# A change to a kernel

A Trainium2 kernel in raw Bass. Each change is traced through the code before it is run; then its result is given, and at the end why.

## The inputs

From the reference program:

~~~python
kernel_name = 'mk_seq_postln_d1_jaxref_r4_2a5f77'
_drawn_inputs = setup_inputs
def setup_inputs(seed: int=0):
    np.random.seed(seed)
    _w = jnp.asarray
    def _L0_attn_setup():
        import jax, jax.numpy as jnp
        import numpy as np
        D_MODEL = 256
        N_HEADS = 16
        KV_HEADS = 4
        D_HEAD = D_MODEL // N_HEADS
        EPS = 1.1920929e-07
        def _rope_factor(n, d_head):
            i = jnp.arange(d_head)
            theta = jnp.power(10000.0, -2.0 * (i // 2).astype(jnp.float32) / d_head)
            pos = jnp.arange(n, dtype=jnp.float32)
            ang = pos[:, None] * theta[None, :]
            cos = jnp.cos(ang)
            sin = jnp.sin(ang) * jnp.where(jnp.arange(n) % 2 == 0, -1.0, 1.0)[:, None]
            return cos + sin
        key = jax.random.key(seed)
        ks = jax.random.split(key, 6)
        b, n = (2, 512)
        s = 1.0 / np.sqrt(D_MODEL)
        return {'x': jax.random.normal(ks[0], (b, n, D_MODEL), dtype=jnp.float32), 'w_q': jax.random.normal(ks[1], (D_MODEL, D_MODEL), dtype=jnp.float32) * s, 'w_k': jax.random.normal(ks[2], (D_MODEL, KV_HEADS * D_HEAD), dtype=jnp.float32) * s, 'w_v': jax.random.normal(ks[3], (D_MODEL, KV_HEADS * D_HEAD), dtype=jnp.float32) * s, 'w_o': jax.random.normal(ks[4], (D_MODEL, D_MODEL), dtype=jnp.float32) * s, 'norm_w': jnp.ones((D_MODEL,), dtype=jnp.float32)}
    _L0_attn_in = _L0_attn_setup()
    def _L0_ffn_setup():
        import jax, jax.numpy as jnp
        import numpy as np
        EPS = 1e-05
        key = jax.random.key(seed)
        kx, kw, kb = jax.random.split(key, 3)
        B, S, K, N = (8, 2048, 256, 256)
        x = jax.random.normal(kx, (B, S, K), dtype=jnp.float32)
        W = jax.random.normal(kw, (N, K), dtype=jnp.float32) * 0.02
        weight_scale = jnp.maximum(jnp.max(jnp.abs(W), axis=1, keepdims=True) / 127.0, EPS)
        weight_int8 = jnp.clip(jnp.round(W / weight_scale), -128, 127).astype(jnp.int8)
        bias = jax.random.normal(kb, (N,), dtype=jnp.float32) * 0.01
        return {'x': x, 'weight_int8': weight_int8, 'weight_scale': weight_scale, 'bias': bias}
    _L0_ffn_in = _L0_ffn_setup()
    _d = {'L0_attn_x': _L0_attn_in['x'], 'L0_attn_w_q': _L0_attn_in['w_q'], 'L0_attn_w_k': _L0_attn_in['w_k'], 'L0_attn_w_v': _L0_attn_in['w_v'], 'L0_attn_w_o': _L0_attn_in['w_o'], 'L0_attn_norm_w': _L0_attn_in['norm_w'], 'L0_ffn_weight_int8': _L0_ffn_in['weight_int8'], 'L0_ffn_weight_scale': _L0_ffn_in['weight_scale'], 'L0_ffn_bias': _L0_ffn_in['bias']}
    _x0 = _d['L0_attn_x']
    _d['L0_attn_x'] = jax.random.normal(jax.random.fold_in(jax.random.key(seed), 1), (8, 1024, 256), dtype=_x0.dtype)
    del _x0
    return _d
def setup_inputs(seed=0):
    import zlib
    import numpy as np
    out = dict(_drawn_inputs(seed))
    spreads = {'L0_attn_norm_w': (1.0, 0.6)}
    factors = {'L0_ffn_bias': 5.845}
    for name, (base, spread) in spreads.items():
        noise = np.random.default_rng([zlib.crc32(name.encode()), seed]).standard_normal(out[name].shape)
        drawn = base * np.exp(spread * noise) if base else spread * noise
        out[name] = jnp.asarray(drawn.astype(out[name].dtype))
    for name, factor in factors.items():
        out[name] = (out[name] * factor).astype(out[name].dtype)
    return out
~~~

## The kernel

This version passes the check below. Parts that the changes do not touch are left out, as marked.

~~~python
P = 128
NB, SEQ, DM = 8, 1024, 256
NH, NKV, DH = 16, 4, 16
TILES = SEQ // P
HALVES = DM // P
UNITS = NH // NKV
CHUNK = 512
NPART = 6
KROWS = NPART * DH
SROWS = KROWS + 3
VW = 32
NEG = -3.0e38
RMS_EPS, LN_EPS, Q_EPS = 1.1920929e-07, 1e-05, 1e-05
MAGIC = 12582912.0
# ... lines 15 to 21 stand in the diff
    c, kt = STEPS_OF_UNIT[s]
    q0 = max(0, kt * P - c * CHUNK)
    return u, c, kt, q0, kt >= 4 * c
DIAGS_OF_UNIT = [i for i, (c, kt) in enumerate(STEPS_OF_UNIT) if kt >= 4 * c]
DIAGS = UNITS * len(DIAGS_OF_UNIT)
# ... lines 27 to 41 left out
NMB = len(MAX_BANKS)
RING = 3
assert NMB % RING == 0 and UNIT_STEPS * NKV % RING == 0
SLOTS = NKV
PV_SLOT = 1
OUT_HEAD, JOB_HEAD, SIDE_HEAD = 2, 0, 2
# ... lines 48 to 75 stand in the diff
    put(_s, "xT", _i, 1)
for _i, _s in enumerate(KV_STEPS):
    put(_s, "kv", _i, 1)
# ... lines 79 to 100 stand in the diff
    def kind_at(i):
        return JOBS[i][0] if i in JOBS else ""
    u, s = divmod(n, UNIT_STEPS)
    due = NMB * (u + 2)
    if s < MAX_STEP:
# ... lines 106 to 114 left out
def jobs_of(b, first, last):
    found = {}
    for n in range(STEPS):
        if n in JOBS:
# ... lines 119 to 127 stand in the diff
    from concourse import mybir
    import concourse.bass as bass
    RMAX = bass.bass_isa.ReduceOp.max
    ALU, ACT, AX = mybir.AluOpType, mybir.ActivationFunctionType, mybir.AxisListType
    F32, BF16, I32 = mybir.dt.float32, mybir.dt.bfloat16, mybir.dt.int32
    with ExitStack() as ctx:
        def sb(name, shape, dt=F32):
            return ctx.enter_context(nc.sbuf_tensor(name, shape, dt))
        def sem(name):
            return ctx.enter_context(nc.semaphore(name))
        rows = sb("rows", [P, NB, TILES, DM])
# ... lines 139 to 147 left out
        ident = sb("ident", [P, P])
# ... lines 149 to 158 left out
        xnT = sb("xnT", [P, HALVES, SEQ])
# ... lines 160 to 165 left out
        maxes = sb("maxes", [P, NKV * TILES, 3])
        minus_max = sb("minus_max", [P, NKV * TILES])
        max_rest = sb("max_rest", [P, NKV * TILES])
        max_parts = sb("max_parts", [P, 3, NKV * TILES], BF16)
        max_rows = sb("max_rows", [3 * NKV * TILES, P], BF16)
# ... lines 171 to 181 stand in the diff
        rstd = sb("rstd", [P, TILES])
        shift = sb("shift", [P, TILES])
        amax = sb("amax", [P, 4])
# ... lines 185 to 189 left out
        minus_mean = sb("minus_mean", [P, TILES])
        rounded = xnT.rearrange("p h (a n) -> p (h a) n", a=2)
        y_bias = qkv.rearrange("p h (a n) -> p (h a) n", a=2)
        xqT = parts[:, 0, 0:2].rearrange("p s (a n) -> p (s a) n", a=2)
# ... lines 194 to 200 stand in the diff
        ps_j = ctx.enter_context(nc.psum_tensor("ps_j", [P, CHUNK], F32))
        ps_j_bf = ps_j[:, :].bitcast(BF16)
        banks_a = [ps_t[:, 0], ps_t[:, 1], ps_t[:, 2], ps_o[:, :]]
        banks_b = [ps_m[:, 0], ps_m[:, 1], ps_m[:, 2], ps_j[:, :]]
# ... lines 205 to 210 stand in the diff
        x_in = sem("x_in")
        built = sem("built")
        scaled = sem("scaled")
# ... lines 214 to 219 left out
        full = {k: sem(f"full_{k}") for k in NJOB}
        free = {k: sem(f"free_{k}") for k in NJOB}
        free_v = sem("free_v")
# ... lines 223 to 236 left out
        max_in = sem("max_in")
        scores = sem("scores")
        exped = sem("exped")
# ... lines 240 to 246 stand in the diff
        y_done = sem("y_done")
        amax_part = sem("amax_part")
        amax_done = sem("amax_done")
# ... lines 250 to 262 left out
        z_mv = sem("z_mv")
        fln_chain = sem("fln_chain")
        o_done = sem("o_done")
# ... lines 266 to 276 stand in the diff
                eng.wait_ge(w_in, 16)
            eng.wait_ge(semaphore, value)
        def wait_read(eng, kind, i, b):
            eng.wait_ge(free[kind], b * NJOB[kind] + i + 1)
            if kind == "kv":
                eng.wait_ge(free_v, b * NJOB[kind] + i + 1)
        def wait_full(eng, kind, i, b):
            eng.wait_ge(full[kind], b * NJOB[kind] + i + 1)
        @block.sync
        def _(sp):
            sp.dma_start(rows[:, 0], x[0].rearrange("(t p) d -> p t d", p=P)).then_inc(x0_in, 16)
            for h in range(HALVES):
                half = slice(h * P, (h + 1) * P)
                sp.dma_start(w_q_sb[:, h], w_q[half]).then_inc(w_in, 16)
                sp.dma_start(w_kv_sb[:, h, 0:64], w_k[half]).then_inc(w_in, 16)
                sp.dma_start(w_kv_sb[:, h, 64:128], w_v[half]).then_inc(w_in, 16)
                sp.dma_start(w_o_sb[:, h], w_o[half]).then_inc(w_in, 16)
                sp.dma_start(w8_sb[:, h, 0:2 * DM], w8[half].bitcast(I32)).then_inc(w_in, 16)
                sp.dma_start(norm_sb[:, h:h + 1], norm_w[half].rearrange("(p o) -> p o", o=1)).then_inc(w_in, 16)
            sp.dma_start(rope_sb[:, :], rope).then_inc(w_in, 16)
            sp.dma_start(wscale_sb[:, :], wscale.rearrange("n o -> o n").to_broadcast([P, DM])).then_inc(z_free[0], 16)
            sp.dma_start(bias_sb[:, :], bias.rearrange("(o n) -> o n", o=1).to_broadcast([P, DM])).then_inc(z_free[1], 16)
            def load_x(batches, landed):
                for b in batches:
                    sp.dma_start(rows[:, b], x[b].rearrange("(t p) d -> p t d", p=P)).then_inc(landed, 16)
            def store_parts(sec, b):
                if not (isinstance(b, int) and b == 0):
                    wait_apart(sp, (k_in, q0_in, q1_in)[sec], b * 96)
                sp.wait_ge(part3, b * 6 + 2 * sec + 2)
                n = (NKV, 8, 8)[sec] * DH
                sp.dma_start(scratch[sec, 0:n], parts[0:n, sec % 2]).then_inc(parts_out, 16)
            def load_stack(stack, sec, heads, order, b, landed):
                sp.wait_ge(parts_out, b * 48 + 16 * sec + 16)
                for t, part in enumerate(order):
                    src = scratch[sec, 0:heads * DH, part].rearrange("(h d) n -> d h n", d=DH)
                    sp.dma_start(stack[t * DH:(t + 1) * DH, 0:heads], src).then_inc(landed, 16)
            Q_ORDER, K_ORDER = (0, 0, 0, 1, 1, 2), (0, 1, 2, 0, 1, 0)
            def load_k(b, par):
                load_stack(kst[par], 0, NKV, K_ORDER, b, k_in)
            def load_q(half, b):
                load_stack(qst[half], 1 + half, 8, Q_ORDER, b, (q0_in, q1_in)[half])
            def load_max(u, b):
                wait_read(sp, "max", u, b)
                h0 = NKV * (u % 2)
                for s in range(3):
                    n = NKV * TILES
                    dst = qst[u // 2][KROWS + s:KROWS + s + 1, h0:h0 + NKV].rearrange("o h (t q) -> o (h t) q", q=P)
                    sp.dma_start(dst, max_rows[n * s:n * (s + 1), :]).then_inc(max_in, 16)
            store_parts(0, 0)
            load_k(0, 0)
            sp.wait_ge(part3, 4)
            for heads, out_ in ((slice(0, NKV), first_out), (slice(NKV, 8), parts_out)):
                at = slice(heads.start * DH, heads.stop * DH)
                sp.dma_start(scratch[1, at], parts[at, 1]).then_inc(out_, 16)
            for heads, out_, value, in_ in ((slice(0, NKV), first_out, 16, first_in), (slice(NKV, 8), parts_out, 32, q0_in)):
                sp.wait_ge(out_, value)
                for t, part in enumerate(Q_ORDER):
                    src = scratch[1, heads.start * DH:heads.stop * DH, part].rearrange("(h d) n -> d h n", d=DH)
                    sp.dma_start(qst[0][t * DH:(t + 1) * DH, heads], src).then_inc(in_, 16)
# ... lines 336 to 362 stand in the diff
            every_batch(sp, store_result)
            for par in range(2):
# ... lines 365 to 371 stand in the diff
                elif before:
                    wait_read(pe, *before)
                if kind == "xT":
                    pe.wait_ge(xn_done, b * 4 + i + 1)
                    for h in range(HALVES):
                        for t in range(2):
                            last = pe.transpose(bank_[:, (2 * h + t) * P:(2 * h + t + 1) * P],
                                                xn[:, i % 2, t, h * P:(h + 1) * P], ident[:, :])
                elif kind == "kv":
                    wait_read(pe, "xT", 3, b)
# ... lines 382 to 389 left out
                elif kind == "vT":
                    for t in range(TILES):
                        last = pe.transpose(bank_[:, t * 64:(t + 1) * 64], qkv[64:128, 0, t * P:(t + 1) * P],
                                            ident[64:128, 64:128])
                elif kind == "max":
# ... lines 395 to 415 stand in the diff
                u, k = divmod(i, NMB)
                qt, heads, k0, length, _ = MAX_BANKS[k]
                if i % NMB == 0:
# ... lines 419 to 429 left out
                if i >= RING or not (isinstance(b, int) and b == 0):
                    pe.wait_ge(bank_read, b * UNITS * NMB + i - RING + 1)
# ... lines 432 to 436 left out
            def scores_t(b, par, n, head):
                u, c, kt, q0, _ = step_of(n)
                if n % UNIT_STEPS == 0 and head == 0:
                    pe.wait_ge(max_in, (b * UNITS + u) * 48 + 48)
                i = n * NKV + head
                if i >= RING or not (isinstance(b, int) and b == 0):
                    pe.wait_ge(exped, b * STEPS * NKV + i - RING + 1)
                pe.matmul(ps_t[:, i % RING, q0:CHUNK], kst[par][:, head, kt * P:(kt + 1) * P],
                          qst[u // 2][:, NKV * (u % 2) + head, c * CHUNK + q0:(c + 1) * CHUNK],
                          start=True, stop=True).then_inc(scores, 1)
            def times_v(b, par, n):
                u, c, kt, q0, diag = step_of(n)
                pe.wait_ge(exped, (b * STEPS + n + 1) * NKV)
                if diag:
                    pe.wait_ge(maskd, b * DIAGS + diags_before(n) + 1)
                if kt == 0:
                    if isinstance(b, int) and b == 0 and n == 0:
                        pe.wait_ge(w8T_done, 1)
                    else:
                        pe.wait_ge(o_read, b * 8 + 2 * u + c)
                    if u == 0 and c == 0:
                        wait_read(pe, "vT", 0, b)
# ... lines 459 to 472 left out
            before = ("q", 3, 0)
            wait_read(pe, *before)
# ... lines 475 to 481 left out
            def batch(b, par, prior, first, last):
                before = ("max", 0, b)
                jobs = jobs_of(b, first, last)
                for n in range(STEPS):
# ... lines 486 to 502 left out
                    if n in jobs:
                        kind, i, of, other = jobs[n]
                        job(kind, i, of, par ^ other, before)
                        before = (kind, i, of)
            every_batch(pe, batch)
# ... lines 508 to 519 stand in the diff
                    pe.wait_ge(quantised, k + 1)
                    if not first:
                        pe.wait_ge(xqT_done, k - 3)
                    for h in range(HALVES):
# ... lines 524 to 542 left out
        def _(act):
            def sumsq_pair(i, b, second):
# ... lines 545 to 548 left out
                else:
                    if isinstance(b, int) and b == 1:
                        act.wait_ge(x1_in, 16)
                    else:
                        act.wait_ge(x_in, 16 * (NB - 2))
                    if i == 0:
                        act.wait_ge(rms_done, b)
                t = 2 * i + second
# ... lines 557 to 564 stand in the diff
                if kind == "xT":
                    if later and i == 0:
                        wait_full(act, "q", 3, b - 1)
                    act.activation(xnT[:, :, 2 * i * P:2 * (i + 1) * P], bank_.rearrange("p (h n) -> p h n", h=HALVES),
                                   ACT.Copy).then_inc(free["xT"], 1)
                elif kind == "kv":
                    if later and i == 0:
                        act.wait_ge(rest_done, b * 6)
                        wait_full(act, "vT", 0, b - 1)
                    act.activation(qkv[64:128, 0, i * CHUNK:(i + 1) * CHUNK], bank_[64:128], ACT.Copy).then_inc(free_v, 1)
                elif kind == "vT":
                    act.activation(vst[par][:, :, :, 0:DH], bank_.rearrange("p (t j d) -> p t j d", t=TILES, d=DH),
                                   ACT.Copy).then_inc(free["vT"], 1)
                elif kind == "max":
# ... lines 579 to 589 stand in the diff
                    act.wait_ge(free["kv"], b * 2 + c + 1)
                    act.wait_ge(free_v, b * 2 + c + 1)
                else:
                    act.wait_ge(free["q"], b * 4 + h - 1)
                if c == 0 and (sec == 2 or not (isinstance(b, int) and b == 0)):
                    act.wait_ge(parts_out, b * 48 + (0, -16, 16)[sec])
                cols = slice(c * CHUNK, (c + 1) * CHUNK)
                act.activation(parts[:, sec % 2, 0, cols], qkv[:, sec % 2, cols], ACT.Copy).then_inc(part1, 1)
            def second_part(h, b):
                sec, c = divmod(h, 2)
                act.wait_ge(rest_done, b * 6 + h + 1)
                cols = slice(c * CHUNK, (c + 1) * CHUNK)
                act.activation(parts[:, sec % 2, 1, cols], rest[:, cols], ACT.Copy).then_inc(part2, 1)
# ... lines 603 to 609 stand in the diff
                               scale=DH ** -0.5).then_inc(exped, 1)
# ... lines 611 to 623 stand in the diff
                sumsq_pair(i, 0, True)
            def split_section(sec):
# ... lines 626 to 636 left out
            act.activation(w8T[:, :, :], ps_o[:, :].bitcast(BF16)[:, 0:4 * P].rearrange("p (h n) -> p h n", h=HALVES),
                           ACT.Copy).then_inc(w8T_done, 1)
            job("max", 0, 0, 0)
            def batch(b, par, prior, first, last):
                jobs = jobs_of(b, first, last)
                for n in range(STEPS):
                    u, s = divmod(n, UNIT_STEPS)
                    for head in range(NKV):
# ... lines 645 to 659 left out
                        if not last and head == 3 and n in PART_STEPS:
                            first_part(PART_STEPS.index(n), b + 1)
                        if not first and head in (SIDE_HEAD, 3) and 0 <= n - NORM_STEP < 4:
                            normalise(b - 1, 2 * (n - NORM_STEP) + (head == 3))
# ... lines 664 to 671 stand in the diff
            def result(g, par, t):
                if t == 0:
                    act.wait_ge(fln_chain, g * 3 + 3)
                act.activation(z[par][:, t], z[par][:, t], ACT.Identity, scale=z_rstd[par][:, t:t + 1],
                               bias=z_shift[par][:, t:t + 1]).then_inc(o_done, 1)
            def transposed(i, k, fresh):
# ... lines 678 to 680 left out
                act.activation(xqT[:, i], banks_a[i], ACT.Identity, bias=minus_magic[:, :]).then_inc(xqT_done, 1)
            def quantise(g, i, fresh):
# ... lines 683 to 685 left out
                act.activation(rounded[:, i], rows[:, g, 2 * i:2 * i + 2].rearrange("p t d -> p (t d)"), ACT.Identity,
                               scale=inv_scale[:, :], bias=magic_sb[:, :]).then_inc(quantised, 1)
# ... lines 688 to 704 left out
            for t in range(TILES):
                result(NB - 1, 1, t)
# ... lines 707 to 713 stand in the diff
                    if i == 0 and not (isinstance(b, int) and b == 0):
                        dve.wait_ge(rest_done, b * 6)
                    cols = slice(i * CHUNK, (i + 1) * CHUNK)
                    dve.tensor_tensor(qkv[0:64, 0, cols], bank_[0:64], rope_sb[0:64, cols], ALU.mult).then_inc(free["kv"], 1)
                elif kind == "q":
                    half, c = divmod(i, 2)
                    cols = slice(c * CHUNK, (c + 1) * CHUNK)
                    if i == 2:
# ... lines 722 to 744 stand in the diff
                    wait_apart(dve, stats_done, b * 4 + i + 1)
                    for t in (2 * i, 2 * i + 1):
                        last = dve.bn_aggr(mean_var[:, t], stats[:, t])
                    last.then_inc(mv_done, 1)
            def bank(b, i):
# ... lines 750 to 752 left out
                wait_apart(dve, bank_full, b * UNITS * NMB + i + 1)
                if k == 0 and not (isinstance(b, int) and b == 0 and i == 0):
                    wait_apart(dve, max_done, b * UNITS + u)
# ... lines 756 to 762 left out
                if diag:
                    if i >= 2 or not (isinstance(b, int) and b == 0):
                        wait_apart(dve, bank_read, b * UNITS * NMB + i - 1)
# ... lines 766 to 769 left out
                if k == NMB - 1:
                    dve.wait_ge(bank_read, b * UNITS * NMB + i + 1)
# ... lines 772 to 777 stand in the diff
                    wait_apart(dve, amax_done, b)
                dve.tensor_reduce(amax_new[:, i:i + 1], rows[:, b, 2 * i:2 * i + 2].rearrange("p t d -> p (t d)"), AX.X,
# ... lines 780 to 783 left out
            def remainder(h, b):
                sec, c = divmod(h, 2)
                cols = slice(c * CHUNK, (c + 1) * CHUNK)
# ... lines 787 to 789 left out
                dve.tensor_tensor(rest[:, cols], qkv[:, sec % 2, cols], parts[:, sec % 2, 0, cols], ALU.subtract).then_inc(rest_done, 1)
            def third_part(h, b):
                sec, c = divmod(h, 2)
                cols = slice(c * CHUNK, (c + 1) * CHUNK)
                dve.wait_ge(part2, b * 6 + h + 1)
                dve.tensor_tensor(parts[:, sec % 2, 2, cols], rest[:, cols], parts[:, sec % 2, 1, cols], ALU.subtract).then_inc(part3, 1)
            dve.wait_ge(w_in, W_LOADS * 16)
            for h in range(HALVES):
                for w in (w_q_sb, w_kv_sb):
                    dve.tensor_scalar(w[:, h], w[:, h], norm_sb[:, h:h + 1], None, ALU.mult).then_inc(scaled, 1)
# ... lines 800 to 820 left out
            def batch(b, par, prior, first, last):
                jobs = jobs_of(b, first, last)
                for n in range(STEPS):
                    if n - 1 in jobs:
                        kind, i, of, other = jobs[n - 1]
                        job(kind, i, of, par ^ other)
                    for slot in range(SLOTS):
                        for i in banks_at(n, first)[slot]:
                            if i < UNITS * NMB:
# ... lines 830 to 842 stand in the diff
            dve.tensor_reduce(amax_row[:, :], amax[:, :], AX.X, ALU.max).then_inc(amax_done, 1)
            dve.wait_ge(amax_all_done, 1)
            dve.tensor_scalar(x_scale[:, :], amax_all[:, :], 1.0 / 127.0, Q_EPS, ALU.mult, ALU.max).then_inc(scale_chain, 1)
            dve.wait_ge(scale_chain, 1)
            dve.reciprocal(inv_scale[:, :], x_scale[:, :]).then_inc(scale_done, 1)
            def ffn(g, par, prior, first, last):
                for i in range(4):
# ... lines 850 to 854 left out
                    dve.scalar_tensor_tensor(out=pair, in0=banks_b[i].rearrange("p (t n) -> p t n", t=2),
                                             scalar=x_scale[:, :], in1=wscale_sb[:, :].unsqueeze(1).broadcast_to([P, 2, DM]),
                                             op0=ALU.mult, op1=ALU.mult).then_inc(acc_read, 1)
# ... lines 858 to 878 left out
        def _(pool):
# ... lines 880 to 889 left out
            def rms(b):
                wait_apart(pool, sumsq_done, b * 8 + 8)
                pool.tensor_scalar(meansq[:, :], sumsq[:, :], 1.0 / DM, RMS_EPS, ALU.mult, ALU.add).then_inc(rms_chain, 1)
                pool.wait_ge(rms_chain, b + 1)
                pool.tensor_tensor(inv_rms[:, :], meansq[:, :], minus_half[:, :], ALU.pow).then_inc(rms_done, 1)
            def scale_rows(i, b):
                if i == 0:
                    pool.wait_ge(rms_done, b + 1)
                if i >= 2 or not (isinstance(b, int) and b == 0):
                    pool.wait_ge(full["xT"], b * 4 + i - 1)
                t = slice(2 * i, 2 * i + 2)
                pool.tensor_tensor(xn[:, i % 2], rows[:, b, t], inv_rms[:, t].unsqueeze(2).broadcast_to([P, 2, DM]),
                                   ALU.mult).then_inc(xn_done, 1)
            def remainder(h, b):
                sec, c = divmod(h, 2)
                cols = slice(c * CHUNK, (c + 1) * CHUNK)
# ... lines 906 to 908 left out
                pool.tensor_tensor(rest[:, cols], qkv[:, sec % 2, cols], parts[:, sec % 2, 0, cols], ALU.subtract).then_inc(rest_done, 1)
            def third_part(h, b):
                sec, c = divmod(h, 2)
                cols = slice(c * CHUNK, (c + 1) * CHUNK)
                pool.wait_ge(part2, b * 6 + h + 1)
                pool.tensor_tensor(parts[:, sec % 2, 2, cols], rest[:, cols], parts[:, sec % 2, 1, cols], ALU.subtract).then_inc(part3, 1)
            def split_max(b, u):
                n = b * UNITS + u
                if not (isinstance(b, int) and b == 0 and u == 0):
                    wait_apart(pool, full["max"], n)
# ... lines 919 to 926 left out
            def layer_norm(mv, out_rstd, out_shift, chain, done, value, ready, n, parts_done, tiles=slice(0, TILES)):
# ... lines 928 to 932 left out
                pool.tensor_tensor(out_rstd[:, tiles], var_eps[:, tiles], minus_half[:, tiles], ALU.pow).then_inc(chain, 1)
                pool.wait_ge(chain, n * 3 + 2)
# ... lines 935 to 940 stand in the diff
            def mask(b, n):
                u, c, kt, q0, _ = step_of(n)
                wait_apart(pool, exped, (b * STEPS + n + 1) * NKV)
                block_ = prob[:, n % PROBS, :, q0:q0 + P]
                pool.affine_select(out=block_, in_=block_, compare_op=ALU.is_ge, fill=0.0, base=0,
                                   pattern=[[0, NKV], [1, P]], channel_multiplier=-1).then_inc(maskd, 1)
# ... lines 947 to 950 left out
            pool.tensor_copy(w8_bf[:, :, :], w8_sb[:, :, 0:2 * DM].rearrange("p h (n w) -> p h n w", w=2)[:, :, :, 0]).then_inc(built, 1)
            split_max(0, 0)
            def batch(b, par, prior, first, last):
                for n in range(STEPS):
# ... lines 955 to 962 left out
                    if not last:
                        if n == RMS_STEP:
                            rms(b + 1)
                        if n in SCALE_STEPS:
                            scale_rows(SCALE_STEPS.index(n), b + 1)
                        if n in PART_STEPS:
                            remainder(PART_STEPS.index(n), b + 1)
                        if n - 1 in PART_STEPS:
# ... lines 971 to 978 stand in the diff
            pool.wait_ge(amax_done, NB + 1)
            pool.partition_all_reduce(amax_all[:, :], amax_row[:, :], P, RMAX).then_inc(amax_all_done, 1)
            def ffn(g, par, prior, first, last):
                for i in range(4):
# ... lines 983 to 987 left out
                    pool.tensor_tensor(y_bias[:, i].rearrange("p (t n) -> p t n", t=2), rows[:, g, 2 * i:2 * i + 2],
                                       bias_sb[:, :].unsqueeze(1).broadcast_to([P, 2, DM]), ALU.add).then_inc(biased, 1)
# ... lines 990 to 1013 left out
        if a.dtype.kind in "iu":
# ... lines 1015 to 1023 left out
~~~

## The check

Each version is built for the chip and then run in the instruction-level simulator with its race detector on. The run must end, and the outputs must be finite and agree with the reference within bounds. A version can fail by a data race, a semaphore race, a deadlock, NaN or inf, wrong values, a read of memory that it has not written, or a refusal by the build. The simulator fills memory that was never written with NaN and refuses most reads of bytes that still belong to an earlier tile.

## Change 1, to the kernel above

~~~diff
--- before.py
+++ after.py
@@ -15,7 +15,7 @@
 STEPS_OF_UNIT = [(c, kt) for c in range(SEQ // CHUNK) for kt in range(4 * (c + 1))]
 UNIT_STEPS = len(STEPS_OF_UNIT)
 STEPS = UNITS * UNIT_STEPS
-PROBS = 3
+PROBS = 4
 assert UNIT_STEPS % 2 == 0 and STEPS % PROBS == 0
 def step_of(n):
     u, s = divmod(n, UNIT_STEPS)
@@ -48,28 +48,20 @@
 LEADS = [14, 12, 12, 14]
 FIRST_LEAD = 10
 STEP_ROOM = 384
-PE_ROOM = {"xT": 60, "kv": 180, "q": 180, "vT": 60, "out": 60, "sT": 60, "wo": 180}
-DVE_ROOM = {"kv": 160, "q": 160, "out": 160, "wo": 400}
+PE_ROOM = {"xT": 60, "kv": 180, "q": 180, "vT": 60, "wo": 180}
+DVE_ROOM = {"kv": 160, "q": 160, "wo": 400}
 MAX_STEP = 8
-OUT_STEPS = 2, 6
-ST_STEPS = 3, 5, 9, 11
-WO_STEPS = 4, 7, 10, 12
-XT_STEPS = 13, 15, 16, 17
-KV_STEPS = 19, 21
-VT_STEP = 22
-Q_STEPS = 23, 24, 25, 27
+XT_STEPS = 6, 7, 9, 11
+KV_STEPS = 13, 15
+VT_STEP = 21
+Q_STEPS = 17, 19, 36, 40
+WO_STEPS = 23, 26, 29, 33
 JOBS = {}
 def put(step, kind, i, of=0):
     assert step not in JOBS
     JOBS[step] = (kind, i, of)
 for _u in range(UNITS):
-    put(_u * UNIT_STEPS + OUT_STEPS[1], "out", 2 * _u)
-    if _u:
-        put(_u * UNIT_STEPS + OUT_STEPS[0], "out", 2 * _u - 1)
     put(_u * UNIT_STEPS + MAX_STEP, "max", (_u + 1) % UNITS, 1 if _u == UNITS - 1 else 0)
-put(OUT_STEPS[0], "out", 2 * UNITS - 1, -1)
-for _i, _s in enumerate(ST_STEPS):
-    put(_s, "sT", _i, -1)
 for _i, _s in enumerate(WO_STEPS):
     put(_s, "wo", _i, -1)
 for _i, _s in enumerate(XT_STEPS):
@@ -79,22 +71,31 @@
 put(VT_STEP, "vT", 0, 1)
 for _i, _s in enumerate(Q_STEPS):
     put(_s, "q", _i, 1)
-SUMSQ_STEP = 3
-RMS_STEP = 7
-SCALE_STEPS = [8, 9, 14, 16]
-PART_STEPS = [22, 23, 25, 26, 27, 30]
+SUMSQ_STEP = 0
+RMS_STEP = 4
+SCALE_STEPS = [5, 6, 9, 11]
+PART_STEPS = [15, 17, 19, 21, 38, 42]
+O_STEPS = 5, 13, 17, 25, 29, 37, 41, 49
+FETCH_STEPS = 27, 34, 42, 49
+RECIP_STEPS = 30, 37, 45, 52
+JOIN_STEPS = 33, 40, 48, 55
+def due(steps, n, b, last):
+    for i, s in enumerate(steps):
+        if s == n:
+            return b, i
+        if s == n + STEPS and b:
+            return b - 1, i
+    return None
 FIRST_JOBS = [("xT", 0), ("xT", 1), ("xT", 2), ("xT", 3), ("kv", 0), ("kv", 1), ("q", 0), ("q", 1), ("vT", 0),
               ("q", 2), ("q", 3)]
-LAST_STEPS = 43, 44, 45, 46
-LAST_JOBS = ("sT", 0), ("wo", 0), ("sT", 1), ("wo", 1)
 W_LOADS = 6 * HALVES + 1
 BUILT, INITS = 3, 2
-LN_STEP = 13
-NORM_STEP = 18
-AMAX_STEP = 21
+LN_STEP = 35
+NORM_STEP = 38
+AMAX_STEP = 42
 LAST_MAX = max(JOBS)
 assert JOBS[LAST_MAX][0] == "max" and LAST_MAX + 2 < STEPS
-NJOB = {"xT": 4, "kv": 2, "q": 4, "vT": 1, "max": UNITS, "out": 2 * UNITS, "sT": 4, "wo": 4}
+NJOB = {"xT": 4, "kv": 2, "q": 4, "vT": 1, "max": UNITS, "wo": 4}
 def banks_at(n, first=False):
     def room(i):
         return CHUNK - step_of(i)[3] + STEP_ROOM + PE_ROOM.get(kind_at(i), 0) - DVE_ROOM.get(kind_at(i - 1), 0)
@@ -119,9 +120,6 @@
             kind, i, of = JOBS[n]
             if not (of == -1 and first) and not (of == 1 and last):
                 found[n] = kind, i, b + of, of & 1
-        if last and n in LAST_STEPS:
-            assert n not in found
-            found[n] = *LAST_JOBS[LAST_STEPS.index(n)], b, 0
     return found
 def attention_ffn(nc, x, w_q, w_k, w_v, w_o, norm_w, w8, wscale, bias, rope, out):
     from contextlib import ExitStack
@@ -171,11 +169,11 @@
         masked = sb("masked", [P, 2, NKV, P], BF16)
         prob = sb("prob", [P, PROBS, NKV, CHUNK])
         w8_sb = prob[:, 0].bitcast(I32).rearrange("p (h n) w -> p h (n w)", h=HALVES)
-        o_sb = sb("o_sb", [P, CHUNK])
-        denom_inv = sb("denom_inv", [P, 4, NKV])
-        s_sb = sb("s_sb", [P, TILES, DM])
-        sT = sb("sT", [P, HALVES, 2 * P])
-        resid = sb("resid", [P, TILES, DM])
+        o_sb = sb("o_sb", [P, 2, CHUNK])
+        sT = sb("sT", [P, HALVES, SEQ])
+        denom = sb("denom", [P, 2, NKV * 8])
+        denom_inv = sb("denom_inv", [P, 2, NKV * 8])
+        spread = sb("spread", [P, CHUNK])
         stats = sb("stats", [P, TILES, 6])
         mean_var = sb("mean_var", [P, TILES, 2])
         var_eps = sb("var_eps", [P, TILES])
@@ -194,7 +192,7 @@
         z_mean_var = [sb(f"z_mean_var{p}", [P, TILES, 2]) for p in range(2)]
         z_rstd = [sb(f"z_rstd{p}", [P, TILES]) for p in range(2)]
         z_shift = [sb(f"z_shift{p}", [P, TILES]) for p in range(2)]
-        z = [s_sb, resid]
+        z = [prob[:, p].rearrange("p j (t d) -> p (j t) d", d=DM) for p in range(2)]
         ps_t = ctx.enter_context(nc.psum_tensor("ps_t", [P, RING, CHUNK], F32))
         ps_m = ctx.enter_context(nc.psum_tensor("ps_m", [P, RING, CHUNK], F32))
         ps_o = ctx.enter_context(nc.psum_tensor("ps_o", [P, CHUNK], F32))
@@ -205,6 +203,8 @@
         def first_bank(n):
             return (banks_a[:3] + banks_b)[n % 7]
         scratch = nc.dram_tensor("scratch", [3, P, 3, SEQ], BF16).ap()
+        o_scr = nc.dram_tensor("o_scr", [NB, UNITS, P, SEQ], F32).ap()
+        inv_scr = nc.dram_tensor("inv_scr", [NB, 4, 2 * NKV, CHUNK], F32).ap()
         w_in = sem("w_in")
         x0_in = sem("x0_in")
         x1_in = sem("x1_in")
@@ -240,7 +240,13 @@
         maskd = sem("maskd")
         pv_done = sem("pv_done")
         o_read = sem("o_read")
-        denom = sem("denom")
+        o_out = [sem(f"o_out{c}") for c in range(2)]
+        sT_in = sem("sT_in")
+        denom_in = sem("denom_in")
+        inverted = sem("inverted")
+        inv_out = sem("inv_out")
+        spread_in = sem("spread_in")
+        joined = sem("joined")
         stats_done = sem("stats_done")
         mv_done = sem("mv_done")
         ln_chain = sem("ln_chain")
@@ -266,11 +272,8 @@
         z_free = [sem(f"z_free{p}") for p in range(2)]
         block = ctx.enter_context(nc.Block())
         def every_batch(eng, body):
-            body(0, 0, 0, True, False)
-            with eng.Fori(0, (NB - 2) // 2) as turn:
-                body(turn * 2 + 1, 1, turn, False, False)
-                body(turn * 2 + 2, 0, turn + 1, False, False)
-            body(NB - 1, 1, (NB - 2) // 2, False, True)
+            for b in range(NB):
+                body(b, b % 2, (b - 1) // 2 if b % 2 else b // 2, b == 0, b == NB - 1)
         def wait_apart(eng, semaphore, value):
             if not isinstance(value, int):
                 value = eng.to_reg(value)
@@ -336,27 +339,63 @@
             store_parts(2, 0)
             load_x([1], x1_in)
             load_max(0, 0)
+            def store_o(b, i):
+                u, c = divmod(i, 2)
+                sp.wait_ge(o_read, b * 8 + i + 1)
+                sp.dma_start(o_scr[b, u, :, c * CHUNK:(c + 1) * CHUNK], o_sb[:, c]).then_inc(o_out[c], 16)
+            def fetch(b, i):
+                h, c = divmod(i, 2)
+                cols = slice(c * CHUNK, (c + 1) * CHUNK)
+                k = b * 4 + i
+                if k:
+                    sp.wait_ge(joined, k)
+                if b:
+                    sp.wait_ge(full["wo"], (b - 1) * 4 + 2 * c + 2)
+                sp.wait_ge(o_out[c], (b * 4 + 2 * h + 2) * 16)
+                src = o_scr[b, 2 * h:2 * h + 2].rearrange("u (j r) n -> u j r n", r=VW)
+                sp.dma_start(denom[:, k % 2], src[:, :, DH, cols].rearrange("u j (b t) -> u j b t", t=NKV * 8)).then_inc(denom_in, 16)
+                sp.dma_start(sT[:, h, cols], src[:, :, 0:DH, cols]).then_inc(sT_in, 16)
+            def spread_inverse(b, i):
+                k = b * 4 + i
+                sp.wait_ge(inverted, k + 1)
+                sp.dma_start(inv_scr[b, i].rearrange("h (b t) -> (h b) t", t=NKV * 8), denom_inv[:, k % 2]).then_inc(inv_out, 16)
+                sp.wait_ge(inv_out, (k + 1) * 16)
+                sp.dma_start(spread[:, :], inv_scr[b, i].unsqueeze(1).broadcast_to([2 * NKV, DH, CHUNK])).then_inc(spread_in, 16)
             def batch(b, par, prior, first, last):
-                if not first:
-                    wait_apart(sp, pv_done, b * STEPS)
-                load_q(1, b)
-                load_max(1, b)
-                if first:
-                    load_x(range(2, NB // 2), x_in)
-                load_max(2, b)
-                if first:
-                    load_x(range(NB // 2, NB), x_in)
-                if not last:
-                    store_parts(0, b + 1)
-                    load_k(b + 1, 1 - par)
-                    store_parts(1, b + 1)
-                    wait_apart(sp, pv_done, b * STEPS + 2 * UNIT_STEPS)
-                    load_q(0, b + 1)
-                load_max(3, b)
-                if not last:
-                    store_parts(2, b + 1)
-                    load_max(0, b + 1)
+                for n in range(STEPS):
+                    if n == 0:
+                        if not first:
+                            sp.wait_ge(scores, b * STEPS * NKV)
+                        load_q(1, b)
+                    if at := due(O_STEPS, n, b, last):
+                        store_o(*at)
+                    if at := due(FETCH_STEPS, n, b, last):
+                        fetch(*at)
+                    if at := due(RECIP_STEPS, n, b, last):
+                        spread_inverse(*at)
+                    if n % UNIT_STEPS == MAX_STEP + 2 and n // UNIT_STEPS < UNITS - 1:
+                        load_max(n // UNIT_STEPS + 1, b)
+                    if first and n == 11:
+                        load_x(range(2, NB // 2), x_in)
+                    if first and n == 23:
+                        load_x(range(NB // 2, NB), x_in)
+                    if not last:
+                        if n == PART_STEPS[1] + 2:
+                            store_parts(0, b + 1)
+                            load_k(b + 1, 1 - par)
+                        if n == PART_STEPS[3] + 2:
+                            store_parts(1, b + 1)
+                        if n == 2 * UNIT_STEPS:
+                            sp.wait_ge(scores, (b * STEPS + 2 * UNIT_STEPS) * NKV)
+                            load_q(0, b + 1)
+                        if n == PART_STEPS[5] + 2:
+                            store_parts(2, b + 1)
+                        if n == 3 * UNIT_STEPS + MAX_STEP + 2:
+                            load_max(0, b + 1)
             every_batch(sp, batch)
+            store_o(NB - 1, 7)
+            fetch(NB - 1, 3)
+            spread_inverse(NB - 1, 3)
             def store_result(g, par, prior, first, last):
                 sp.wait_ge(o_done, g * 8 + 8)
                 sp.dma_start(out[g].rearrange("(t p) d -> p t d", p=P), z[par][:, :, :]).then_inc(z_free[par], 16)
@@ -365,7 +404,7 @@
                 sp.wait_ge(z_free[par], (1 + NB // 2) * 16)
         @block.tensor
         def _(pe):
-            def job(kind, i, b, par, before, bank_=ps_j[:, :], tail=False):
+            def job(kind, i, b, par, before, bank_=ps_j[:, :]):
                 if kind == "vT":
                     wait_apart(pe, free["kv"], b * 2 + 2)
                     pe.wait_ge(free_v, b * 2 + 2)
@@ -395,21 +434,11 @@
                     pe.wait_ge(max_chain, (b * UNITS + i) * 4 + 4)
                     last = pe.transpose(ps_j_bf[0:3 * NKV * TILES, 0:P],
                                         max_parts[:, :, :].rearrange("p s n -> p (s n)"), ident_bf[:, :])
-                elif kind == "out":
-                    pe.wait_ge(o_read, b * 8 + i + 1)
-                    for t in range(4):
-                        last = pe.transpose(bank_[:, t * P:(t + 1) * P], o_sb[:, t * P:(t + 1) * P], ident[:, :])
-                elif kind == "sT":
-                    wait_read(pe, "out", 6 if isinstance(b, int) and b == NB - 1 and i < 2 else 7, b)
-                    for h in range(HALVES):
-                        for t in range(2):
-                            last = pe.transpose(bank_[:, (2 * h + t) * P:(2 * h + t + 1) * P],
-                                                s_sb[:, 2 * i + t, h * P:(h + 1) * P], ident[:, :])
                 elif kind == "wo":
-                    wait_read(pe, "sT", i, b)
+                    pe.wait_ge(joined, b * 4 + 3 + i // 2)
                     for t in range(2):
                         for h in range(HALVES):
-                            last = pe.matmul(bank_[:, t * DM:(t + 1) * DM], (xnT[:, h, i * 2 * P:] if tail else sT[:, h])[:, t * P:(t + 1) * P],
+                            last = pe.matmul(bank_[:, t * DM:(t + 1) * DM], sT[:, h, (2 * i + t) * P:(2 * i + t + 1) * P],
                                              w_o_sb[:, h], start=h == 0, stop=h == HALVES - 1)
                 last.then_inc(full[kind], 1)
             def bank(b, par, i):
@@ -508,12 +537,9 @@
             times_v(NB - 1, 1, STEPS - 2)
             times_v(NB - 1, 1, STEPS - 1)
             b = NB - 1
-            job("out", 7, b, 1, ("wo", 1, b))
             pe.wait_ge(bank_read, NB * UNITS * NMB)
-            for i in (2, 3):
-                job("sT", i, b, 1, None, banks_a[i])
-            for i in (2, 3):
-                job("wo", i, b, 1, None, banks_b[i - 2], True)
+            for i in range(4):
+                job("wo", i, b, 1, None, banks_b[i])
             def ffn(g, par, prior, first, last):
                 for i in range(4):
                     k = g * 4 + i
@@ -557,8 +583,8 @@
                 if t >= 2 or not (isinstance(b, int) and b == 0):
                     act.wait_ge(sumsq_done, b * 8 + t - 1)
                 act.activation(junk[:, t % 2], rows[:, b, t], ACT.Square, accum_out=sumsq[:, t:t + 1]).then_inc(sumsq_done, 1)
-            def job(kind, i, b, par, bank_=ps_j[:, :], tail=False):
-                if kind not in ("xT", "kv", "vT", "max", "sT"):
+            def job(kind, i, b, par, bank_=ps_j[:, :]):
+                if kind not in ("xT", "kv", "vT", "max"):
                     return
                 wait_full(act, kind, i, b)
                 later = not (isinstance(b, int) and b == 0)
@@ -579,11 +605,6 @@
                     if not (isinstance(b, int) and b == 0 and i == 0):
                         act.wait_ge(max_in, (b * UNITS + i) * 48)
                     act.activation(max_rows[:, :], ps_j_bf[0:3 * NKV * TILES, 0:P], ACT.Copy).then_inc(free["max"], 1)
-                elif kind == "sT":
-                    if not tail and not (isinstance(b, int) and b == 0 and i == 0):
-                        act.wait_ge(full["wo"], b * 4 + i)
-                    act.activation(xnT[:, :, i * 2 * P:(i + 1) * 2 * P] if tail else sT[:, :, :], bank_.rearrange("p (h n) -> p h n", h=HALVES),
-                                   ACT.Copy).then_inc(free["sT"], 1)
             def first_part(h, b):
                 sec, c = divmod(h, 2)
                 if sec == 0:
@@ -603,7 +624,7 @@
             def exp(b, n, head):
                 u, c, kt, q0, _ = step_of(n)
                 i = n * NKV + head
-                if head == 0 and not (isinstance(b, int) and b == 0 and n < PROBS):
+                if head == 0 and not (b == 0 and n < PROBS):
                     act.wait_ge(pv_done, b * STEPS + n - PROBS + 1)
                 act.wait_ge(scores, b * STEPS * NKV + i + 1)
                 act.activation(prob[:, n % PROBS, head, q0:CHUNK], ps_t[:, i % RING, q0:CHUNK], ACT.Exp,
@@ -611,13 +632,13 @@
             def read_output(b, i):
                 u, c = divmod(i, 2)
                 act.wait_ge(pv_done, b * STEPS + u * UNIT_STEPS + (4, UNIT_STEPS)[c])
-                if not (isinstance(b, int) and b == 0 and i == 0):
-                    act.wait_ge(full["out"], b * 8 + i)
-                act.activation(o_sb[:, :], ps_o[:, :], ACT.Copy).then_inc(o_read, 1)
+                if b or u:
+                    act.wait_ge(o_out[c], (b * 4 + u) * 16)
+                act.activation(o_sb[:, c], ps_o[:, :], ACT.Copy).then_inc(o_read, 1)
             def normalise(b, t, half=0):
                 if t % 4 == 0:
                     act.wait_ge(ln_chain, b * 3 + 3 * half + 3)
-                act.activation(rows[:, b, t], resid[:, t], ACT.Identity, scale=rstd[:, t:t + 1],
+                act.activation(rows[:, b, t], rows[:, b, t], ACT.Identity, scale=rstd[:, t:t + 1],
                                bias=shift[:, t:t + 1]).then_inc(y_done, 1)
             for i in range(4):
                 sumsq_pair(i, 0, False)
@@ -664,8 +685,6 @@
             every_batch(act, batch)
             b = NB - 1
             read_output(b, 7)
-            for i in (2, 3):
-                job("sT", i, b, 1, banks_a[i], True)
             for t in range(TILES):
                 normalise(b, t, t // 4)
             act.wait_ge(scale_done, 1)
@@ -707,7 +726,7 @@
         @block.vector
         def _(dve):
             def job(kind, i, b, par, bank_=ps_j[:, :]):
-                if kind not in ("kv", "q", "out", "wo"):
+                if kind not in ("kv", "q", "wo"):
                     return
                 wait_full(dve, kind, i, b)
                 if kind == "kv":
@@ -722,23 +741,13 @@
                         dve.wait_ge(rest_done, b * 6 + 2)
                         wait_full(dve, "vT", 0, b)
                     dve.tensor_tensor(qkv[:, 1 - half, cols], bank_, rope_sb[:, cols], ALU.mult).then_inc(free["q"], 1)
-                elif kind == "out":
-                    u, c = divmod(i, 2)
-                    o = bank_.rearrange("p (t j w) -> p t j w", t=4, w=VW)
-                    dve.reciprocal(denom_inv[:, :, :], o[:, :, :, DH]).then_inc(denom, 1)
-                    dve.wait_ge(denom, b * 8 + i + 1)
-                    dst = s_sb[:, 4 * c:4 * c + 4, 4 * DH * u:4 * DH * (u + 1)].rearrange("p t (j d) -> p t j d", d=DH)
-                    dve.tensor_tensor(dst, o[:, :, :, 0:DH], denom_inv[:, :, :].unsqueeze(3).broadcast_to([P, 4, NKV, DH]),
-                                      ALU.mult).then_inc(free["out"], 1)
                 elif kind == "wo":
-                    if i == 0 and not (isinstance(b, int) and b == 0):
-                        dve.wait_ge(y_done, b * 8)
-                    dve.scalar_tensor_tensor(out=resid[:, 2 * i:2 * i + 2], in0=rows[:, b, 2 * i:2 * i + 2], scalar=2.0,
+                    dve.scalar_tensor_tensor(out=rows[:, b, 2 * i:2 * i + 2], in0=rows[:, b, 2 * i:2 * i + 2], scalar=2.0,
                                              in1=bank_.rearrange("p (t n) -> p t n", t=2), op0=ALU.mult,
                                              op1=ALU.add).then_inc(free["wo"], 1)
                     wait_read(dve, "wo", i, b)
                     for t in (2 * i, 2 * i + 1):
-                        last = dve.bn_stats(stats[:, t], resid[:, t])
+                        last = dve.bn_stats(stats[:, t], rows[:, b, t])
                     last.then_inc(stats_done, 1)
                     if i == 0 and not (isinstance(b, int) and b == 0):
                         wait_apart(dve, ln_chain, b * 3)
@@ -772,6 +781,12 @@
                     if not (isinstance(b, int) and b == 0 and u == 0):
                         dve.wait_ge(max_chain, (b * UNITS + u) * 4)
                     dve.tensor_reduce(minus_max[:, :], maxes[:, :, :], AX.X, ALU.max, negate=True).then_inc(max_done, 1)
+            def invert(b, i):
+                k = b * 4 + i
+                dve.wait_ge(denom_in, (k + 1) * 16)
+                if k >= 2:
+                    dve.wait_ge(inv_out, (k - 1) * 16)
+                dve.reciprocal(denom_inv[:, k % 2], denom[:, k % 2]).then_inc(inverted, 1)
             def row_amax(i, b):
                 wait_apart(dve, y_done, b * 8 + 2 * i + 2)
                 if not (isinstance(b, int) and b == 0):
@@ -830,13 +845,17 @@
                                 bank(b, i)
                             elif not last:
                                 bank(b + 1, i - UNITS * NMB)
+                    if at := due(RECIP_STEPS, n, b, last):
+                        invert(*at)
                     if not first and 0 <= n - AMAX_STEP < 4:
                         row_amax(n - AMAX_STEP, b - 1)
             every_batch(dve, batch)
             b = NB - 1
-            job("out", 7, b, 1)
+            for i in range(2):
+                job("wo", i, b, 1, banks_b[i])
+            invert(b, 3)
             for i in (2, 3):
-                job("wo", i, b, 1, banks_b[i - 2])
+                job("wo", i, b, 1, banks_b[i])
             for i in range(4):
                 row_amax(i, b)
             dve.wait_ge(amax_done, NB)
@@ -935,6 +954,13 @@
                 pool.tensor_tensor(minus_mean[:, tiles], mv[:, tiles, 0], out_rstd[:, tiles], ALU.mult).then_inc(ln_part, 1)
                 wait_apart(pool, ln_part, parts_done)
                 pool.tensor_scalar(out_shift[:, tiles], minus_mean[:, tiles], -1.0, 0.0, ALU.mult, ALU.add).then_inc(chain, 1)
+            def join(b, i):
+                h, c = divmod(i, 2)
+                cols = slice(c * CHUNK, (c + 1) * CHUNK)
+                k = b * 4 + i
+                pool.wait_ge(sT_in, (k + 1) * 16)
+                pool.wait_ge(spread_in, (k + 1) * 16)
+                pool.tensor_tensor(sT[:, h, cols], sT[:, h, cols], spread[:, :], ALU.mult).then_inc(joined, 1)
             def first_norm(b):
                 layer_norm(mean_var, rstd, shift, ln_chain, mv_done, b * 4 + 4,
                            () if isinstance(b, int) and b == 0 else ((y_done, b * 8),), b, b + 1)
@@ -971,8 +997,12 @@
                             third_part(PART_STEPS.index(n - 1), b + 1)
                     if not first and n == LN_STEP + 1:
                         first_norm(b - 1)
+                    if at := due(JOIN_STEPS, n, b, last):
+                        join(*at)
             every_batch(pool, batch)
             b = NB - 1
+            join(b, 2)
+            join(b, 3)
             for half in range(2):
                 layer_norm(mean_var, rstd, shift, ln_chain, mv_done, b * 4 + 2 * half + 2, ((y_done, b * 8),), b + half,
                            b + half + 1, slice(4 * half, 4 * half + 4))
~~~

### Trace

1. Hunks in order.
- `PROBS` 3→4: the `prob` ring, its modulus and waits.
- Job steps: "out" and "sT" jobs go; xT, kv, vT, q, wo, sumsq, rms, scale, part, LN, norm and amax steps move; `due` and four step lists are new.
- `LAST_JOBS` goes, with its `jobs_of` branch.
- SBUF: `s_sb`, `resid` go; `o_sb` [P,2,512], `sT` [P,2,1024], `denom`, `denom_inv`, `spread` come; `z` aliases `prob`.
- DRAM `o_scr`, `inv_scr`; eight semaphores replace `denom`.
- `every_batch` is unrolled.
- SP: `store_o`, `fetch`, `spread_inverse`, a stepwise batch, `scores` waits instead of `pv_done`.
- PE: wo reads `sT` after `joined`; tail wo jobs use `banks_b`.
- ACT: sT job gone; `read_output` waits `o_out`; normalise is in place.
- DVE: wo writes `rows`; `invert`. Pool: `join`.

2. Constants. UNIT_STEPS = 12 and STEPS = 48, so 48 % 4 == 0. Jobs: xT 6,7,9,11; kv 13,15; q 17,19,36,40; vT 21; wo 23,26,29,33; max 8,20,32,44. All are distinct, LAST_MAX is 44, and 46 < 48 holds. Unrolled `prior` gives 0,0,1,1,2,2,3,3, the old values.

3. Space: prob +8192, o_sb +2048, s_sb and resid -16384, sT +6144, denom +256, denom_inv +192, spread +2048 gives +2496 bytes per partition. The whole total needs left-out lines. Semaphores: five go and eight come.

4. Layout of the new path. `o_scr[b, 2h:2h+2]` becomes [2,4,32,1024]. Rows 0:16 with 512 columns give 2*4*16 = 128 rows for `sT[:, h, cols]`, and partition 64u+16j+d is the feature order `w_o` expects. Row DH gives [2,4,16,32], which is 128 by 32 for `denom[:, k % 2]`. `"h (b t) -> (h b) t"` undoes it, and the broadcast [8,16,512] puts each head's inverse on its 16 partitions. Does a rank difference refuse the DMA? The kept `load_max` pairs [1,32,128] with [32,128], so ranks may differ; element counts agree in all new DMAs. That example differs only by a unit dimension, so a residue of doubt stays. Sources repeat elements, destinations do not, which the Trainium skill's DMA page allows.

5. Are all bytes read actually written? `o_sb[:, c]` is copied from the whole of `ps_o`, stored whole, and only rows 0..16 of each 32 are fetched. `fetch` waits `o_out[c] >= (b*4+2h+2)*16`; fetch(0,0) waits 32, met by stores i=0 (step 5) and i=2 (step 17). fetch(b,2) at 42 needs i=6, issued at 41. fetch(b,3) at n=1 follows store 7 in the same step. Closed.

6. WAR on the new buffers. `read_output` waits `o_out[c] >= (b*4+u)*16`, the earlier stores of that c. `fetch` waits `joined >= k`, so one fetch is outstanding on `sT_in` and `denom_in`; `spread` is rewritten only after join k-1. `invert` waits `inv_out >= (k-1)*16`, so store k-2 is finished. The DMA page warns that two DMAs on one semaphore can fill each other's count; here each next DMA on `sT_in`, `denom_in`, `spread_in`, `inv_out` and `o_out[c]` follows a full wait on its predecessor, directly or through `joined` or `o_read`.

7. sT against wo. fetch(b,0) and (b,2) overwrite columns 0:512 and wait full wo (b-1)*4+2; jobs 0 and 1 read tiles 0..3. The others wait +4. In the other direction, wo 0 and 1 wait `joined >= b*4+3`, covering joins 0 and 2; wo 2 and 3 wait +4. Both halves of the contraction are covered.

8. Can the in-order queues form a cycle? SP 27 waits for wo 1 at PE 26; PE needs `max_in` for unit 2, loaded at SP 22. DVE 30 waits denom_in from SP 27; SP 30 waits DVE 30; Pool 33 waits SP 30. SP 34 waits wo 3 at PE 33 and Pool 33, and then loads max 3, needed at step 36. SP 37 waits o_read 6, whose values need step 35's mask, which `join` at Pool 33 precedes and the one at Pool 40 follows. SP 42 waits Pool 40, which waits SP 37. Across the boundary, Pool n=0 joins (b-1,2) from SP 45, SP n=1 fetches, DVE 4 and SP 4 follow, Pool 7 joins. Each wait points to an earlier step. The exact ACT step of `read_output` is left out, but its waits name stores of the previous unit.

9. SP's relaxed waits. `load_q(1,b)` waits `scores >= b*192`: the matmuls, not the times-V, read qst. Bank reads precede the same unit's scores through max_in. `load_k(b+1)` overwrites the kst last read by batch b-1, also covered. `load_q(0,b+1)` waits for scores through step 23, the end of unit 1. Closed.

10. Part pipeline. kv jobs 13,15 are read by DVE at 14,16, parts at 15,17; q 17,19 → parts 19,21; q 36,40 → parts 38,42. Third parts fall at 16,18,20,22,39,43 and stores at 19,23,44. xT waits `full["q"]` of the previous batch (step 40), then starts at 6, with scales at 5,6,9,11. SP loads the other x tiles at 11 and 23 of batch 0, before batch 1's sumsq for batch 2. Closed.

11. In-place rows. The 2x+wo write comes after sumsq and scale reads of that batch, ordered through xn_done, PE and the scores chain. `wait_read(dve, "wo", i, b)` separates the write from bn_stats. Normalise waits ln_chain from Pool 36, after the DVE wo at 34; amax waits y_done. Dropping `y_done` at wo is harmless because another batch's rows are written.

12. Tail. wo 3 writes `ps_j` with `before` None. Does batch 6's wo 3 still sit unread? DVE reads it at step 34 and waits for its own completion, then executes invert(7,2) at 45; inverted → SP → spread_in → join(7,2) → joined 31, on which PE waits before any tail wo. Ordered. The three `ps_m` banks are covered by the full `bank_read` wait. DVE does wo 0 and 1, then invert 3; wo 0 and 1 need only join 2, and join 3 needs invert 3. No cycle.

13. `z` over `prob[:,0]` and `prob[:,1]`: [P,4,512] regroups to [P,8,256]. DVE writes it only after FFN matmuls, which PE issues after all times-V reads, and MATMULs complete in order by the TensorE page. ACT's exp writes were waited on by PE. Ring slots reuse after `pv_done` at n-3. Closed.

14. Weighing. No race, cycle or wrong index was found. The riskiest new access is the fetch into `sT` under the previous batch's wo, closed by `sp.wait_ge(full["wo"], (b - 1) * 4 + 2 * c + 2)`. What remains is builder acceptance of the rank-mismatched DMAs and the unseen space total. The forecast is a pass.

Verdict before the run: it passes the check (chance of passing: 77 in 100).

### Result

The version failed with a data race.

~~~text
PsumBankConflict: PSUM bank conflict (core 0): PE WRITE(ps_j) and the earlier Activation READ(ps_j) both use PSUM bank 7, partitions 0-31, and nothing orders them: the earlier instruction is Activation instruction #144 and engine PE is only synchronized with Activation instructions through #143.
Prior Instruction I-10486 : ACT Activation wait:S[max_in]>=96 out=[dt.bfloat16@max_rows_set:[[128, 96], [1, 128]]] in=[dt.bfloat16@ps_j_set:[[1024, 96], [1, 128]], 0, 1, 0] func=ActivationFunctionType.Copy  update:S[free_max]++1
Current Instruction I-1578 :  PE Matmult wait:S[free_v]>=4 out=[dt.float32@ps_j_set:[[512, 128], [1, 64]]] in=[dt.float32@ident_set+8256:[[128, 64], [1, 64]], dt.float32@qkv_set+131072:[[2048, 64], [1, 128]]] start_tensor_calc=True stop_tensor_calc=True is_transpose=True tile_size=(64, 128) tile_position=(64, 0) 
~~~

## Trying a fix

PE has not waited for Activation #144, which reads `ps_j` (bank 7). Its `max_in>=96` equals `(b * UNITS + i) * 48` at b=0, i=2: the "max" job of step 20. The PE matmult waits `free_v>=4`, that is `b * 2 + 2` at b=1: the "vT" transpose of step 21. In the PE `job`, "vT" takes the `if` branch and skips `wait_read(pe, *before)`. At the old steps 21 and 22 its predecessor was "kv", so the `free["kv"]` and `free_v` waits covered the bank. `VT_STEP = 21` behind `KV_STEPS = 13, 15` leaves "max" as predecessor. The repair can add the wait for `free["max"]` >= 3. Waiting on `before` keeps the new schedule and fits any predecessor; no other printed kind skips it.

~~~diff
--- before.py
+++ after.py
@@ -409,5 +409,5 @@
                     wait_apart(pe, free["kv"], b * 2 + 2)
                     pe.wait_ge(free_v, b * 2 + 2)
-                elif before:
+                if before:
                     wait_read(pe, *before)
                 if kind == "xT":
~~~

The "vT" transpose now follows the Activation copy that raises `free["max"]` to 3. That copy's own waits name only the "max" job already issued and `load_max(1, b)` from SP step 10, so likely no cycle forms. The startup "vT" may gain a wait, likely on an earlier job's read and so harmless. The remaining risk is a second fault in the new DMA path or tail that this early stop hid. Chance of passing: 77 in 100.

The patched version passed the check.

The run confirms that the bank conflict is gone and that the job order kept by the change passes; the patched version was not run on a chip. The patch cures the fault: PE gives up only the unsafe overlap of "vT" with the reading of the preceding "max" result. The wait that the startup "vT" may gain rests on left-out lines, as the forecast's "likely" allows. The printed lines show no other place to mend.

## Why change 1 failed

Each job on the shared `ps_j` must wait for the previous job's reader; the rule is in the code and the message. Before the change the two kv waits gave that cover.

A chip could be harmed, depending on timing. The Trainium skill's PSUM page has a TensorE write at the same time as a ScalarE read in one bank and quadrant raise `PSUM_COLLISION` with wrong read data, and an earlier PE write would destroy the maxima.

The trace in hindsight. Step 2 listed vT 21 and max 20 and noted of the list that "All are distinct". Distinct steps do not protect a bank that consecutive jobs share. Step 10 then followed kv, q and the parts by their data and closed without asking which job stood in front of vT. No step visited the printed head of PE's `job`, where `if kind == "vT":` and `elif before:` made the two waits exclusive. Sorting the steps gives kv 15, q 17, q 19, max 20, vT 21. Before the change the order was kv 19, max 20, kv 21, vT 22.

Step 14's "No race, cycle or wrong index was found" therefore missed one, and its choice of riskiest access, the fetch into `sT`, passed over the reordered `ps_j` jobs. Step 12 did check the predecessor on `ps_j`, but only for the tail. Step 8's closing "Each wait points to an earlier step" is too strong: its own SP 30 waits for DVE 30, in the same step. That wait makes no cycle, since from SP the `invert` at DVE 30 needs only the DMA of SP 27 and earlier ones. The counts rechecked in steps 3, 5, 9 and 12 (2496 bytes, five semaphores removed and eight added, 192, 31) stand. The patched version adds a wait and leaves them as they are.

To carry over. When a change reorders jobs that share one PSUM bank, list each job's new predecessor and find the wait that covers that predecessor's reader. Look first at any job kind whose branch replaces the general wait with one fitted to its old predecessor.
